# A change to a kernel

A Trainium2 kernel in raw Bass. Each change is traced through the code before it is run; then its result is given, and at the end why.

## The kernel

This version passes the check below. Parts that the changes do not touch are left out, as marked.

~~~python
import concourse.bass as bass
from concourse import mybir
from contextlib import ExitStack
def build(nc, x, src, dst, edge_type_5, etw, wq, bq, wk, bk, wv, bv, wiq, biq, wik, bik, wiv, biv, wo, bo,
          gat_w, gat_a, out):
    f32, bf16, i32 = mybir.dt.float32, mybir.dt.bfloat16, mybir.dt.int32
    ALU, ACT, AX = mybir.AluOpType, mybir.ActivationFunctionType, mybir.AxisListType
    N, F = x.shape
    P = 128
    KC = F // P
    HEADS, HD = 16, F // 16
    HALF = F // 2
    SCALE = HD ** -0.5
    EC = 32
    EP = src.shape[0] // EC
    EG = 4
# ... lines 17 to 19 left out
    TR = 256
    TPM = F // TR
    NRAW, NWT = 6, 6
    STREAM = [wq, wk, wiq, wik, wv, wiv, wo]
# ... lines 24 to 30 stand in the diff
        return tile - tile % TPM
    ctx = ExitStack()
    with ctx:
        def sb(name, shape, dt=f32):
            return ctx.enter_context(nc.sbuf_tensor(name, shape, dt))
        def ps(name):
            return ctx.enter_context(nc.psum_tensor(name, [P, 512], f32))
        def sem(name):
            return ctx.enter_context(nc.semaphore(name))
        raw = sb("raw", [P, NRAW, KC * TR])
        wt = sb("wt", [P, NWT, KC * TR])
        gat_w_sb = sb("gat_w_sb", [P, KC, 2 + F])
        x_nodes = sb("x_nodes", [N, F])
        scratch = sb("scratch", [P, F])
        xT = sb("xT", [P, KC, N])
        qT = sb("qT", [P, KC, N])
        kT = sb("kT", [P, KC, N])
# ... lines 48 to 61 stand in the diff
        ident = sb("ident", [P, P])
        NB = 7
        bias_rows = sb("bias_rows", [NB * KC, P])
# ... lines 65 to 80 stand in the diff
        mask_part = sb("mask_part", [N, N])
        countT = sb("countT", [N, N])
        absentT = sb("absentT", [N, N])
        etw_all = sb("etw_all", [N, 4])
        etw_a = sb("etw_a", [N, 4])
# ... lines 86 to 90 left out
        z_exp = sb("z_exp", [N, N])
# ... lines 92 to 103 stand in the diff
        yT = vT
        x1 = x_nodes
# ... lines 106 to 111 left out
        final = probsT[:, :, :].rearrange("p h n -> p (h n)")[:, 0:F]
        acc = [ps(f"acc{i}") for i in range(2)]
        wide = [ps(f"wide{i}") for i in range(2)]
        misc = [ps(f"misc{i}") for i in range(4)]
# ... lines 116 to 122 stand in the diff
        gat_a_in, out_done = sem("gat_a_in"), sem("out_done")
        wt_ready, tile_done = sem("wt_ready"), sem("tile_done")
        acc_read, wide_read = sem("acc_read"), sem("wide_read")
# ... lines 126 to 135 stand in the diff
        scores_psum, masked_ready, probs_ready, probsT_psum, probsT_ready = (
            sem("scores_psum"), sem("masked_ready"), sem("probs_ready"), sem("probsT_psum"),
            sem("probsT_ready"))
        mix_psum, mixed_ready, oT_psum, oT_ready = (
            sem("mix_psum"), sem("mixed_ready"), sem("oT_psum"), sem("oT_ready"))
        yT_ready, y_psum, var_ready, x1_ready = (
            sem("yT_ready"), sem("y_psum"), sem("var_ready"), sem("x1_ready"))
        wsum_ready, wa_ready, wa_sum_ready, neg_mean_ready, mean_psum, mean_rows_ready, rstd_ready = (
            sem("wsum_ready"), sem("wa_ready"), sem("wa_sum_ready"), sem("neg_mean_ready"),
            sem("mean_psum"), sem("mean_rows_ready"), sem("rstd_ready"))
        h_psum, h_ready, dots_psum, logits_ready, spread_psum, gexp_in, gexp_out, adj_ready = (
            sem("h_psum"), sem("h_ready"), sem("dots_psum"), sem("logits_ready"), sem("spread_psum"),
            sem("gexp_in"), sem("gexp_out"), sem("adj_ready"))
        wa_prod_ready, wa1_ready = sem("wa_prod_ready"), sem("wa1_ready")
# ... lines 150 to 153 left out
        AGG, VEPS, RSTD, NEGM, MHALF, STAT = 0, 2, 3, 4, 5, 96
        ROWSUM, ROWINV, NMAX, DOTS, AL, INV = 32, 48, 64, 80, 84, 86
        def col(c, w=1, p=N):
            return small[0:p, c:c + w]
# ... lines 158 to 164 left out
            return (head % 2) * 2 + head // 8
# ... lines 166 to 172 stand in the diff
            m, t = matrix_of(tile), tile % TPM
            w = STREAM[tile // TPM]
# ... lines 175 to 177 left out
        def load_bands(queue, tile, bands):
            m, slot, rows = matrix_of(tile), tile % NRAW, tile_rows(tile)
            if tile >= NRAW:
                queue.wait_ge(wt_ready, 2 * (tile - NRAW + 1))
            for a in bands:
                to = raw[32 * a:32 * a + 32, slot, :].rearrange("p (c i) -> p c i", c=8)
                if m == T_WO:
                    for g in range(2):
                        i0 = 512 * g + 128 * a
                        queue.dma_start(to[:, :, 128 * g:128 * g + 128], rows[:, :, i0:i0 + 128]
                                        ).then_inc(raw_in[slot], 16)
                else:
                    queue.dma_start(to, rows[:, :, 256 * a:256 * a + 256]).then_inc(raw_in[slot], 16)
        def load_first_half(queue, j, bands):
            rows = wq.rearrange("(A j t b) i -> t j b A i", A=4, j=2, t=TPM, b=32)[0]
            for a in bands:
# ... lines 194 to 217 stand in the diff
                sp.dma_start(out[:, cols], final[:, cols]).then_inc(out_done, 16)
            sp.wait_ge(out_done, 32)
        @block.gpsimd
        def _(pool):
            links = [0]
            def link(ins):
                links[0] += 1
                ins.then_inc(pool_chain, 1)
                pool.wait_ge(pool_chain, links[0])
            link(nc.gpsimd.memset(ident[:, :], 0.0))
            nc.gpsimd.affine_select(out=ident[:, :], in_=ident[:, :], compare_op=ALU.not_equal, fill=1.0,
                                    base=0, pattern=[[-1, P]], channel_multiplier=1).then_inc(ident_ready, 1)
# ... lines 230 to 237 stand in the diff
                               biv.rearrange("(g a k d) -> g k a d", g=2, a=4, k=4)[g]
                               ).then_inc(bias_in, 16)
            pool.dma_start(etw_all[:, :], etw.rearrange("(o n) -> o n", o=1).to_broadcast([N, 4])
                           ).then_inc(etw_in, 16)
            link(nc.gpsimd.memset(later[:, :], 1.0))
# ... lines 243 to 251 stand in the diff
                           allow_small_or_imprecise_dtypes=True)
            nc.gpsimd.affine_select(out=later[:, :], in_=later[:, :], compare_op=ALU.is_gt, fill=0.0,
                                    base=0, pattern=[[1, EP]], channel_multiplier=-1)
# ... lines 255 to 300 stand in the diff
        @block.scalar
        def _(act):
            links = [0]
            def link(ins):
                links[0] += 1
# ... lines 306 to 327 stand in the diff
            dest = {T_WQ: (qT, 0), T_WK: (kT, 1), T_WIQ: (q2T, 4), T_WIK: (k2T, 5), T_WV: (vT, 2)}
            def evacuate(tile, turn):
                act.wait_ge(tile_done, tile + 1)
                m, t = matrix_of(tile), tile % TPM
                to, brow = dest[m]
                for j in range(2):
                    chunk = 4 * j + t if m in BANDED_OUT else 2 * t + j
                    last = nc.scalar.activation(to[:, chunk, :], acc[turn % 2][:, j * N:(j + 1) * N],
                                                ACT.Identity,
# ... lines 337 to 377 stand in the diff
            act.wait_ge(rstd_ready, 1)
# ... lines 379 to 400 left out
        def _(dve):
            links = [0]
            def link(ins):
                links[0] += 1
                ins.then_inc(dve_chain, 1)
                dve.wait_ge(dve_chain, links[0])
            arrived = [0] * NRAW
            def transpose_tile(tile):
# ... lines 409 to 412 left out
                if tile >= NWT:
                    dve.wait_ge(tile_done, tile - NWT + 1)
                for j in range(2):
# ... lines 416 to 422 left out
                        o = wt[:, to, :].rearrange("p (k j c b) -> p j c k b", k=KC, j=2, b=32)[:, j]
# ... lines 424 to 436 stand in the diff
                dve.wait_ge(latest_psum, g + 1)
                nc.vector.tensor_reduce(latest_g[:, g, :], misc[g % 4][0:N, 0:EG * N].rearrange(
                    "p (c n) -> p n c", c=EG), AX.X, ALU.max).then_inc(latest_read, 1)
            def build_mask():
                dve.wait_ge(latest_read, EC // EG)
# ... lines 442 to 451 left out
                for w in range(4):
                    link(nc.vector.tensor_scalar(weight_term[:, :], mask_part[:, :], float(w),
                                                 etw_soft[:, w:w + 1], ALU.is_equal, ALU.mult))
                    ins = nc.vector.tensor_tensor(mask[:, :], mask[:, :], weight_term[:, :], ALU.add)
                    if w < 3:
                        link(ins)
# ... lines 458 to 464 stand in the diff
                        out=probs[:, hh, :], in0=misc[b][0:N, s * N:(s + 1) * N], scalar=SCALE,
                        in1=mask[:, :], op0=ALU.mult, op1=ALU.add)
                link(last)
                heads = probs[:, HEADS_OF[b][0]:HEADS_OF[b][-1] + 1:2, :]
                nc.vector.tensor_reduce(col(NMAX + 4 * b, 4), heads, AX.X, ALU.max, negate=True
                                        ).then_inc(masked_ready, 1)
            def statistics(parts):
                count = 0
                for part in parts:
                    ins = nc.vector.bn_stats(col(STAT + 6 * count, 6), part)
                    count += 1
# ... lines 476 to 482 stand in the diff
            transpose_tile(0)
            def products_with_a(ks):
                for k in ks:
                    dve.wait_ge(gat_w_in[k // 2], 64)
                    if k:
                        dve.wait_ge(wa_ready, k)
                    nc.vector.scalar_tensor_tensor(
                        out=junk[:, :], in0=w_cols[:, k, :], scalar=1.0, in1=gat_a_all[:, 0, :],
                        op0=ALU.mult, op1=ALU.mult, accum_out=wa[:, k, 0:1]).then_inc(wa_ready, 1)
            def divide_mix(g):
                dve.wait_ge(mix_psum, g + 1)
                to = mixed[:, g * HALF:(g + 1) * HALF].rearrange("p (e f a d) -> p e a f d", e=2, f=2, a=4)
                heads = acc[g][0:N, :].rearrange("p (a e f d) -> p e a f d", a=4, e=2, f=2)
                inv = col(ROWINV + 8 * g, 8).rearrange("p (a e f d) -> p e a f d", a=4, e=2, f=1)
                for e in range(2):
                    nc.vector.tensor_tensor(to[:, e], heads[:, e], inv[:, e].to_broadcast([N, 4, 2, 32]),
                                            ALU.mult).then_inc(mixed_ready, 1)
            def evacuate_oT(g):
                dve.wait_ge(oT_psum, g + 1)
                nc.vector.tensor_tensor(
                    oT[:, 4 * g:4 * g + 4, :], misc[g][:, 0:4 * N].rearrange("p (c n) -> p c n", c=4),
                    biasT[:, 6 * KC + 4 * g:6 * KC + 4 * g + 4].rearrange("p (c n) -> p c n", n=1)
                    .to_broadcast([P, 4, N]), ALU.add).then_inc(oT_ready, 1)
            def residual_1(b):
                dve.wait_ge(tile_done, T_WO + 2 * b + 2)
                for i in range(4):
                    chunk = 4 * (i % 2) + 2 * b + i // 2
                    nc.vector.scalar_tensor_tensor(
# ... lines 511 to 571 stand in the diff
            dve.wait_ge(wa1_ready, KC)
            nc.vector.tensor_reduce(wa_sum[:, :], wa.rearrange("p k a -> p a k"), AX.X, ALU.add
# ... lines 574 to 576 left out
            nc.vector.tensor_scalar(col(NEGM), col(AGG), -1.0, None, ALU.mult).then_inc(neg_mean_ready, 1)
# ... lines 578 to 625 left out
        def _(pe):
# ... lines 627 to 630 left out
            for k in range(KC):
                last = nc.tensor.transpose(misc[k // 4][:, (k % 4) * N:(k % 4 + 1) * N],
                                           x_band[:, k * P:(k + 1) * P], ident[0:N, 0:N])
                if k % 4 == 3:
                    last.then_inc(xT_psum, 1)
# ... lines 636 to 643 stand in the diff
                pe.wait_ge(edge_conv, 1)
# ... lines 645 to 650 stand in the diff
                m, slot = matrix_of(tile), tile % NWT
                if turn >= 2:
                    pe.wait_ge(acc_read, turn - 1)
# ... lines 654 to 659 stand in the diff
                                                wt[:, slot, k * TR + j * P:k * TR + (j + 1) * P],
                                                rhs[:, k, :], start=(k == 0), stop=(k == KC - 1))
                last.then_inc(tile_done, 1)
            def row_products(tile, part):
# ... lines 664 to 666 left out
                for i in range(4 * part, 4 * part + 4):
                    k = order[i]
                    if tile == T_WIV and i % 2 == 0:
                        pe.wait_ge(acc_read, T_WV + i // 2 + 1)
                    last = nc.tensor.matmul(wide[t // 2][0:N, (t % 2) * TR:(t % 2 + 1) * TR],
                                            vT[:, k, :], wt[:, slot, k * TR:(k + 1) * TR],
                                            start=(i == 0), stop=(i == KC - 1))
                if part == 1:
                    last.then_inc(tile_done, 1)
# ... lines 676 to 684 stand in the diff
                for j in range(EG):
                    last = nc.tensor.matmul(misc[g % 4][0:N, j * N:(j + 1) * N], src_hot[:, EG * g + j, :],
                                            dst_val[:, EG * g + j, :], start=True, stop=True)
                last.then_inc(latest_psum, 1)
            sources = {T_WQ: xT, T_WK: xT, T_WIQ: qT, T_WIK: kT, T_WV: xT}
            for tile in range(T_WIV):
                if tile == T_WIQ:
                    pe.wait_ge(acc_read, T_WK)
# ... lines 693 to 725 stand in the diff
                                                    q2T[rows, hh // 2, :], k2T[rows, hh // 2, :],
                                                    start=True, stop=True)
                        last.then_inc(scores_psum, 1)
            pe.wait_ge(count_ready, 1)
            def mix_heads(g):
                pe.wait_ge(wide_read, g + 1)
                for hh in range(8 * g, 8 * g + 8):
                    last = nc.tensor.matmul(acc[g][0:N, (hh % 8) * HD:(hh % 8 + 1) * HD],
                                            probsT[:, 4 * bank_of(hh) + slot_of(hh), :],
                                            v2[:, hh * HD:(hh + 1) * HD], start=True, stop=True)
                last.then_inc(mix_psum, 1)
# ... lines 737 to 743 left out
            def project(t, g, js):
# ... lines 745 to 747 left out
                for j in js:
                    i = 2 * (t % 2) + j
                    for k in range(4 * g, 4 * g + 4):
                        at = k * TR + j * P
                        last = nc.tensor.matmul(misc[2 + t // 2][:, i * N:(i + 1) * N],
                                                wt[:, tile % NWT, at:at + P], oT[:, k, :],
                                                start=(i == 0 and k == 0), stop=(k == KC - 1),
# ... lines 755 to 778 stand in the diff
# ... lines 779 to 785 left out
            def graph_products(part, ks):
                cols = slice(0, TR) if part == 0 else slice(TR, 2 + PIECES[0].stop)
                for k in ks:
                    last = nc.tensor.matmul(acc[part][0:N, 0:cols.stop - cols.start], yT[:, k, :],
# ... lines 790 to 866 left out
~~~

## The check

Each version is built for the chip and then run in the instruction-level simulator with its race detector on. The run must end, and the outputs must be finite and agree with the reference within bounds. A version can fail by a data race, a semaphore race, a deadlock, NaN or inf, wrong values, a read of memory that it has not written, or a refusal by the build. The simulator fills memory that was never written with NaN and refuses most reads of bytes that still belong to an earlier tile.

## Change 1, to the kernel above

~~~diff
--- before.py
+++ after.py
@@ -24,7 +24,8 @@
     TILES = TPM * len(STREAM)
     T_WQ, T_WK, T_WIQ, T_WIK, T_WV, T_WIV, T_WO = [TPM * m for m in range(7)]
     BANDED_OUT = (T_WQ, T_WK, T_WV, T_WO)
-    GAT_W_AFTER = (T_WIV + 1, T_WIV + 3, T_WO + 1, T_WO + 3)
+    GAT_W_AFTER = (12, 15, 18, 21)
+    BANK_ORDER = (0, 2, 1, 3)
     HALVED_LOADS = 1
     EVEN_BANDS, ODD_BANDS = (0, 1), (2, 3)
     def matrix_of(tile):
@@ -48,14 +49,13 @@
         vT = sb("vT", [P, KC, N])
         q2T = sb("q2T", [P, KC, N])
         k2T = sb("k2T", [P, KC, N])
-        v2 = sb("v2", [N, F])
-        probs = sb("probs", [N, HEADS, N])
-        probsT = sb("probsT", [N, HEADS, N])
-        mixed = sb("mixed", [N, F])
+        probs_all = sb("probs", [P, HEADS, N])
+        probsT_all = sb("probsT", [P, HEADS, N])
+        v2_mixed = sb("v2_mixed", [P, 2, F])
         gat_a_all = sb("gat_a_all", [P, 2, F])
-        wsum = sb("wsum", [P, F])
+        wsum = sb("wsum", [P, 3 * P])
         wa_sum = sb("wa_sum", [P, 2])
-        wa_prod = sb("wa_prod", [P, F])
+        wa_prod = sb("wa_prod", [P, 2, F])
         ones = sb("ones", [P, N])
         mean_rows = sb("mean_rows", [P, N])
         logit_parts = sb("logit_parts", [N, 4])
@@ -65,16 +65,18 @@
         biasT = sb("biasT", [P, NB * KC])
         small = sb("small", [P, 256])
         edge_rows_i = sb("edge_rows_i", [2 * EC, 3, EP], i32)
-        edge_rows = sb("edge_rows", [2 * EC, 3, EP])
-        edge_cols = sb("edge_cols", [EP, 3, EC])
+        edge_rows = sb("edge_rows", [EC, 3, EP])
+        edge_cols = sb("edge_cols", [EP, 4, EC])
         edge_work = sb("edge_work", [EP, 5, EC])
-        key_weights = sb("key_weights", [2 * EC, EP], bf16)
-        own_chunk = sb("own_chunk", [2 * EC, EC])
+        keys_bf = sb("keys_bf", [2 * EC, EP], bf16)
+        own_weight = sb("own_weight", [2 * EC, EC], bf16)
         later = sb("later", [EP, EP])
         node_ids = sb("node_ids", [EP, N])
         chunk_base = sb("chunk_base", [EP, EC])
         diag3 = sb("diag3", [N, N])
-        latest_g = sb("latest_g", [N, EC // EG, N])
+        latest_all = sb("latest_g", [P, EC // EG, N])
+        latest_g = latest_all[0:N, :, :]
+        apart = latest_all[0:EP, 0:4, :]
         latest = sb("latest", [N, N])
         latest_i = sb("latest_i", [N, N], i32)
         mask = sb("mask", [N, N])
@@ -92,12 +94,15 @@
         attention = sb("attention", [N, N])
         wa = gat_w_sb[:, :, 0:2]
         w_cols = gat_w_sb[:, :, 2:2 + F]
-        region = gat_w_sb[:, :, :].rearrange("p k n -> p (k n)").bitcast(bf16)
-        key_rows = region[0:2 * EC, 0:EC * EP]
-        at = EC * EP
-        src_hot = region[0:EP, at:at + EC * N].rearrange("p (c n) -> p c n", c=EC)
-        dst_hot = region[0:EP, at + EC * N:at + 2 * EC * N].rearrange("p (c n) -> p c n", c=EC)
-        dst_val = region[0:EP, at + 2 * EC * N:at + 3 * EC * N].rearrange("p (c n) -> p c n", c=EC)
+        def as_hot(t):
+            return t.bitcast(bf16)[0:EP, 0:EC * N].rearrange("p (c n) -> p c n", c=EC)
+        src_hot = as_hot(probs_all[:, :, :].rearrange("p h n -> p (h n)"))
+        dst_hot = as_hot(probsT_all[:, :, :].rearrange("p h n -> p (h n)"))
+        dst_val = as_hot(v2_mixed[:, :, :].rearrange("p a n -> p (a n)"))
+        probs = probs_all[0:N, :, :]
+        probsT = probsT_all[0:N, :, :]
+        v2 = v2_mixed[0:N, 0, :]
+        mixed = v2_mixed[0:N, 1, :]
         x_band = scratch[0:N, :]
         junk = scratch
         oT = qT
@@ -116,7 +121,7 @@
         z_banks = (wide[0], wide[1], misc[3], misc[2])
         sums_banks = (misc[0], misc[3])
         raw_in = [sem(f"raw_in{i}") for i in range(NRAW)]
-        x_in, bias_in, natural_in = sem("x_in"), sem("bias_in"), sem("natural_in")
+        x_in, bias_in = sem("x_in"), sem("bias_in")
         edge_in, edge_low_in, etw_in = sem("edge_in"), sem("edge_low_in"), sem("etw_in")
         first_in = [[sem(f"first_in{tile}{j}") for j in range(2)] for tile in range(HALVED_LOADS)]
         gat_w_in = [sem(f"gat_w_in{g}") for g in range(4)]
@@ -126,10 +131,10 @@
         x_band_ready = sem("x_band_ready")
         ident_ready, xT_psum, xT_ready, bias_psum, bias_ready = (
             sem("ident_ready"), sem("xT_psum"), sem("xT_ready"), sem("bias_psum"), sem("bias_ready"))
-        pool_const, edge_conv, edge_psum, edge_cols_ready, keys_placed = (
-            sem("pool_const"), sem("edge_conv"), sem("edge_psum"), sem("edge_cols_ready"), sem("keys_placed"))
-        keys_psum, keys_compared, kept_ready, hot_ready, val_ready = (
-            sem("keys_psum"), sem("keys_compared"), sem("kept_ready"), sem("hot_ready"), sem("val_ready"))
+        pool_const, edge_conv, edge_psum, edge_cols_ready = (
+            sem("pool_const"), sem("edge_conv"), sem("edge_psum"), sem("edge_cols_ready"))
+        keys_psum, keys_compared, src_hot_ready, dst_hot_ready, val_ready = (
+            sem("keys_psum"), sem("keys_compared"), sem("src_hot_ready"), sem("dst_hot_ready"), sem("val_ready"))
         latest_psum, latest_read, count_psum, count_ready = (
             sem("latest_psum"), sem("latest_read"), sem("count_psum"), sem("count_ready"))
         etw_pre, etw_ln, mask_ready = sem("etw_pre"), sem("etw_ln"), sem("mask_ready")
@@ -166,7 +171,7 @@
         def slot_of(head):
             return (head // 2) % 4
         HEADS_OF = [[hh for hh in range(HEADS) if bank_of(hh) == b] for b in range(4)]
-        HEAD_ORDER = [hh for b in range(4) for hh in HEADS_OF[b]]
+        HEAD_ORDER = [hh for b in BANK_ORDER for hh in HEADS_OF[b]]
         def quarter(t, n):
             return t[0:N, 0:4 * n].rearrange("p (c n) -> p c n", c=4)
         def tile_rows(tile):
@@ -194,24 +199,23 @@
                 to = raw[32 * a:32 * a + 32, 0, :].rearrange("p (A j i) -> p j A i", A=4, j=2)
                 queue.dma_start(to[:, j], rows[j, :, :, 256 * a:256 * a + 256]
                                 ).then_inc(first_in[0][j], 16)
+        def load_gat_w(queue, g, bands):
+            gw = gat_w.rearrange("(a k b) n -> a b k n", a=4, k=KC)
+            for a in bands:
+                queue.dma_start(w_cols[32 * a:32 * a + 32, 2 * g:2 * g + 2, :],
+                                gw[a, :, 2 * g:2 * g + 2, :]).then_inc(gat_w_in[g], 16)
+        def load(queue, tile, bands):
+            load_bands(queue, tile, bands)
+            if tile in GAT_W_AFTER:
+                load_gat_w(queue, GAT_W_AFTER.index(tile), bands)
         block = ctx.enter_context(nc.Block())
         @block.sync
         def _(sp):
-            def load_gat_w(g):
-                if g == 0:
-                    sp.wait_ge(count_psum, 1)
-                    sp.wait_ge(latest_psum, EC // EG)
-                gw = gat_w.rearrange("(a k b) n -> a b k n", a=4, k=KC)
-                for a in range(4):
-                    sp.dma_start(w_cols[32 * a:32 * a + 32, 2 * g:2 * g + 2, :],
-                                 gw[a, :, 2 * g:2 * g + 2, :]).then_inc(gat_w_in[g], 16)
-            sp.dma_start(x_nodes[:, :], x).then_inc(x_in, 16)
+            sp.dma_start(x_nodes[0:N // 2, :], x[0:N // 2, :]).then_inc(x_in, 16)
             for j in range(2):
                 load_first_half(sp, j, EVEN_BANDS)
             for tile in range(HALVED_LOADS, TILES):
-                load_bands(sp, tile, EVEN_BANDS)
-                if tile in GAT_W_AFTER:
-                    load_gat_w(GAT_W_AFTER.index(tile))
+                load(sp, tile, EVEN_BANDS)
             for half in range(2):
                 sp.wait_ge(final_ready, half + 1)
                 cols = OUT_PARTS[half]
@@ -230,8 +234,9 @@
             for m, b in enumerate((bq, bk, bv, bo)):
                 pool.dma_start(bias_rows[KC * m:KC * m + KC, :].rearrange("k (a d) -> k a d", a=4),
                                b.rearrange("(a k d) -> k a d", a=4, k=KC)).then_inc(bias_in, 16)
-            pool.dma_start(bias_rows[KC * 5:KC * 6, :], bik.rearrange("(k p) -> k p", p=P)
-                           ).then_inc(bias_in, 16)
+            for m, b in ((4, biq), (5, bik)):
+                pool.dma_start(bias_rows[KC * m:KC * m + KC, :], b.rearrange("(k p) -> k p", p=P)
+                               ).then_inc(bias_in, 16)
             for g in range(2):
                 pool.dma_start(bias_rows[KC * 6 + 4 * g:KC * 6 + 4 * g + 4, :]
                                .rearrange("k (a d) -> k a d", a=4),
@@ -243,9 +248,8 @@
             link(nc.gpsimd.memset(diag3[:, :], 0.0))
             nc.gpsimd.memset(ones[:, :], 1.0)
             nc.gpsimd.memset(small[:, MHALF:MHALF + 1], -0.5)
-            link(nc.gpsimd.memset(key_weights[:, :], 1.0))
-            nc.gpsimd.memset(key_weights[0:EC, :], float(N))
-            nc.gpsimd.tensor_tensor(own_chunk[:, :], ident[0:2 * EC, 0:EC], ident[0:2 * EC, EC:2 * EC], ALU.add)
+            link(nc.gpsimd.tensor_copy(own_weight[:, :], ident[0:2 * EC, EC:2 * EC]))
+            link(nc.gpsimd.tensor_scalar(own_weight[0:EC, :], ident[0:EC, 0:EC], float(N), None, ALU.mult))
             nc.gpsimd.iota(node_ids[:, :], pattern=[[1, N]], base=0, channel_multiplier=0,
                            allow_small_or_imprecise_dtypes=True)
             nc.gpsimd.iota(chunk_base[:, :], pattern=[[4, EC]], base=3, channel_multiplier=0,
@@ -255,46 +259,47 @@
             nc.gpsimd.affine_select(out=diag3[:, :], in_=diag3[:, :], compare_op=ALU.not_equal, fill=3.0,
                                     base=0, pattern=[[-1, N]], channel_multiplier=1).then_inc(pool_const, 1)
             pool.wait_ge(edge_in, 48)
-            nc.gpsimd.tensor_copy(edge_rows[0:EC, :, :], edge_rows_i[0:EC, :, :]).then_inc(edge_conv, 1)
-            pool.wait_ge(edge_conv, 1)
+            link(nc.gpsimd.tensor_copy(edge_rows[:, :, :], edge_rows_i[0:EC, :, :]))
             pool.wait_ge(edge_low_in, 16)
-            nc.gpsimd.tensor_copy(edge_rows[EC:2 * EC, 0, :], edge_rows_i[EC:2 * EC, 0, :]).then_inc(edge_conv, 1)
-            pool.wait_ge(edge_conv, 2)
+            nc.gpsimd.tensor_copy(keys_bf[:, :], edge_rows_i[:, 0, :]).then_inc(edge_conv, 1)
             pool.wait_ge(pool_const, 1)
-            nc.gpsimd.tensor_tensor(key_rows.rearrange("p (c e) -> p c e", c=EC),
-                                    edge_rows[:, 0:1, :].to_broadcast([2 * EC, EC, EP]),
-                                    own_chunk[:, :].rearrange("p (c e) -> p c e", e=1)
-                                    .to_broadcast([2 * EC, EC, EP]), ALU.mult).then_inc(keys_placed, 1)
             pool.wait_ge(edge_cols_ready, 1)
-            for k, hot in enumerate((src_hot, dst_hot)):
-                link(nc.gpsimd.tensor_tensor(hot, node_ids[:, :].rearrange("p (c n) -> p c n", c=1)
-                                        .to_broadcast([EP, EC, N]),
-                                        edge_cols[:, k, :].rearrange("p (c n) -> p c n", n=1)
-                                        .to_broadcast([EP, EC, N]), ALU.subtract))
-                nc.gpsimd.tensor_scalar(hot, hot, 0.0, None, ALU.is_equal).then_inc(hot_ready, 1)
-            pool.wait_ge(hot_ready, 2)
-            pool.wait_ge(kept_ready, 1)
+            link(nc.gpsimd.tensor_scalar(edge_work[:, 2, :], edge_cols[:, 2, :], 0.0, 4.0, ALU.is_equal,
+                                         ALU.mult))
+            link(nc.gpsimd.tensor_tensor(edge_work[:, 2, :], edge_work[:, 2, :], edge_cols[:, 2, :], ALU.add))
+            nc.gpsimd.tensor_tensor(edge_work[:, 3, :], edge_work[:, 2, :], chunk_base[:, :], ALU.add)
+            link(nc.gpsimd.tensor_tensor(src_hot, node_ids[:, :].rearrange("p (c n) -> p c n", c=1)
+                                         .to_broadcast([EP, EC, N]),
+                                         edge_cols[:, 0, :].rearrange("p (c n) -> p c n", n=1)
+                                         .to_broadcast([EP, EC, N]), ALU.subtract))
+            nc.gpsimd.tensor_scalar(src_hot, src_hot, 0.0, None, ALU.is_equal).then_inc(src_hot_ready, 1)
+            pool.dma_start(gat_a_all[:, :, :].rearrange("p a n -> p (a n)"), gat_a.to_broadcast([P, 2 * F])
+                           ).then_inc(gat_a_in, 16)
+            pool.wait_ge(keys_compared, EC // EG)
+            link(nc.gpsimd.tensor_scalar(edge_work[:, 4, :], edge_work[:, 1, :], 0.5, None, ALU.is_lt))
+            link(nc.gpsimd.tensor_tensor(edge_work[:, 4, :], edge_work[:, 4, :], edge_work[:, 3, :], ALU.mult))
+            pool.wait_ge(dst_hot_ready, EC // EG)
             nc.gpsimd.tensor_tensor(dst_val, dst_hot,
                                     edge_work[:, 4, :].rearrange("p (c n) -> p c n", n=1)
                                     .to_broadcast([EP, EC, N]), ALU.mult).then_inc(val_ready, 1)
-            pool.dma_start(gat_a_all[:, :, :].rearrange("p a n -> p (a n)"), gat_a.to_broadcast([P, 2 * F])
-                           ).then_inc(gat_a_in, 16)
             pool.wait_ge(gat_a_in, 16)
-            for g in range(4):
-                pool.wait_ge(gat_w_in[g], 64)
-                for k in (2 * g, 2 * g + 1):
-                    if k:
-                        pool.wait_ge(wa1_ready, k)
-                    nc.gpsimd.tensor_tensor(wa_prod[:, :], w_cols[:, k, :], gat_a_all[:, 1, :], ALU.mult
-                                            ).then_inc(wa_prod_ready, 1)
-                    if k == 0:
-                        continue
-                    first = w_cols[:, 0, :] if k == 1 else wsum[:, :]
-                    ins = nc.gpsimd.tensor_tensor(wsum[:, :], first, w_cols[:, k, :], ALU.add)
-                    if k < KC - 1:
-                        link(ins)
-                    else:
-                        ins.then_inc(wsum_ready, 1)
+            for k in range(KC):
+                if k % 2 == 0:
+                    pool.wait_ge(gat_w_in[k // 2], 64)
+                if k == 2:
+                    pool.wait_ge(mask_ready, 1)
+                if k >= 2:
+                    pool.wait_ge(wa1_ready, k - 1)
+                nc.gpsimd.tensor_tensor(wa_prod[:, k % 2, :], w_cols[:, k, :], gat_a_all[:, 1, :], ALU.mult
+                                        ).then_inc(wa_prod_ready, 1)
+                if k == 0:
+                    continue
+                first = w_cols[:, 0, 0:3 * P] if k == 1 else wsum[:, :]
+                ins = nc.gpsimd.tensor_tensor(wsum[:, :], first, w_cols[:, k, 0:3 * P], ALU.add)
+                if k < KC - 1:
+                    link(ins)
+                else:
+                    ins.then_inc(wsum_ready, 1)
             for turn in range(2):
                 pool.wait_ge(var_ready, turn + 1)
                 nc.gpsimd.tensor_tensor(col(RSTD), col(VEPS), col(MHALF), ALU.pow).then_inc(rstd_ready, 1)
@@ -306,22 +311,20 @@
                 ins.then_inc(act_chain, 1)
                 act.wait_ge(act_chain, links[0])
             nc.scalar.preload_act_table_set("natural_log_exp_and_others")
-            load_first_half(act, 0, ODD_BANDS)
-            act.dma_start(bias_rows[KC * 4:KC * 5, :], biq.rearrange("(k p) -> k p", p=P)
-                          ).then_inc(natural_in, 16)
-            load_first_half(act, 1, ODD_BANDS)
+            act.dma_start(x_nodes[N // 2:N, :], x[N // 2:N, :]).then_inc(x_in, 16)
+            for j in range(2):
+                load_first_half(act, j, ODD_BANDS)
+            for tile in range(HALVED_LOADS, 3):
+                load(act, tile, ODD_BANDS)
+            for g in range(2):
+                act.wait_ge(xT_psum, g + 1)
+                nc.scalar.activation(xT[:, 4 * g:4 * g + 4, :], misc[g][:, 0:4 * N].rearrange(
+                    "p (c n) -> p c n", c=4), ACT.Copy).then_inc(xT_ready, 1)
+            load(act, 3, ODD_BANDS)
             for k, e in enumerate((src, dst, edge_type_5)):
                 act.dma_start(edge_rows_i[0:EC, k, :], e.rearrange("(c e) -> c e", c=EC)).then_inc(edge_in, 16)
             act.dma_start(edge_rows_i[EC:2 * EC, 0, :], dst.rearrange("(c e) -> c e", c=EC)
                           ).then_inc(edge_low_in, 16)
-            for tile in range(HALVED_LOADS, 3):
-                load_bands(act, tile, ODD_BANDS)
-            for g in range(2):
-                act.wait_ge(xT_psum, g + 1)
-                nc.scalar.activation(xT[:, 4 * g:4 * g + 4, :], misc[g][:, 0:4 * N].rearrange(
-                    "p (c n) -> p c n", c=4), ACT.Copy).then_inc(xT_ready, 1)
-            for tile in range(3, NRAW):
-                load_bands(act, tile, ODD_BANDS)
             act.wait_ge(bias_psum, 1)
             nc.scalar.activation(biasT[:, :], misc[2][:, 0:NB * KC], ACT.Copy).then_inc(bias_ready, 1)
             act.wait_ge(bias_ready, 1)
@@ -337,41 +340,67 @@
                                                 bias=biasT[:, KC * brow + chunk:KC * brow + chunk + 1])
                 last.then_inc(acc_read, 1)
             def exps(b):
-                act.wait_ge(masked_ready, b + 1)
+                act.wait_ge(masked_ready, BANK_ORDER.index(b) + 1)
                 for hh in HEADS_OF[b]:
                     nc.scalar.activation(probs[:, hh, :], probs[:, hh, :], ACT.Exp,
                                          bias=col(NMAX + 4 * b + slot_of(hh)),
                                          accum_out=col(ROWSUM + hh)).then_inc(probs_ready, 1)
             def add_up(k):
                 act.wait_ge(wa_prod_ready, k + 1)
-                nc.scalar.activation(wa_prod[:, :], wa_prod[:, :], ACT.Copy, accum_out=wa[:, k, 1:2]
-                                     ).then_inc(wa1_ready, 1)
+                nc.scalar.activation(wa_prod[:, k % 2, :], wa_prod[:, k % 2, :], ACT.Copy,
+                                     accum_out=wa[:, k, 1:2]).then_inc(wa1_ready, 1)
+            def place_dst(g):
+                for j in range(EG):
+                    last = nc.scalar.activation(apart[:, j, :], node_ids[:, :], ACT.Square, scale=-1.0,
+                                                bias=edge_cols[:, 1, EG * g + j:EG * g + j + 1])
+                link(last)
+                ins = nc.scalar.activation(dst_hot[:, EG * g:EG * g + EG, :], apart, ACT.Relu, scale=-1.0, bias=1.0)
+                ins.then_inc(dst_hot_ready, 1)
+                act.wait_ge(dst_hot_ready, g + 1)
+            def evacuate_probsT(banks):
+                for b in banks:
+                    act.wait_ge(probsT_psum, BANK_ORDER.index(b) + 1)
+                    nc.scalar.activation(probsT[:, 4 * b:4 * b + 4, :], quarter(misc[b], N), ACT.Copy
+                                         ).then_inc(probsT_ready, 1)
+            def evacuate_v2(half):
+                act.wait_ge(tile_done, T_WIV + 2 * half + 2)
+                nc.scalar.activation(v2[:, half * HALF:(half + 1) * HALF], wide[half][0:N, :], ACT.Copy
+                                     ).then_inc(wide_read, 1)
             for tile in range(T_WIV):
                 evacuate(tile, tile)
-                load_bands(act, tile + NRAW, ODD_BANDS)
-                if tile == TPM:
+                if tile == 0:
+                    load(act, 4, ODD_BANDS)
+                if tile < 15:
+                    load(act, tile + 5, ODD_BANDS)
+                if tile >= 14:
+                    load(act, tile + 6, ODD_BANDS)
+                if tile == 3:
+                    act.wait_ge(edge_psum, 1)
+                    nc.scalar.activation(edge_cols[:, :, :], misc[3][0:EP, 0:4 * EC].rearrange(
+                        "p (k c) -> p k c", k=4), ACT.Copy).then_inc(edge_cols_ready, 1)
+                    act.wait_ge(edge_cols_ready, 1)
+                    act.wait_ge(pool_const, 1)
+                if 4 <= tile < 4 + EC // EG:
+                    place_dst(tile - 4)
+                if tile == 12:
                     act.wait_ge(etw_pre, 1)
                     link(nc.scalar.activation(etw_a[:, :], etw_a[:, :], ACT.Exp))
                     nc.scalar.activation(etw_a[:, :], etw_a[:, :], ACT.Ln, bias=1.0).then_inc(etw_ln, 1)
-                if tile == T_WV + 1:
-                    add_up(0)
-                if tile > T_WV:
-                    exps(tile - T_WV - 1)
+                if tile in (17, 18):
+                    add_up(tile - 17)
+            exps(0)
+            load(act, T_WO + 2, ODD_BANDS)
+            exps(2)
+            load(act, T_WO + 3, ODD_BANDS)
+            evacuate_probsT((0, 2))
+            evacuate_v2(0)
+            exps(1)
             exps(3)
-            load_bands(act, T_WIV + NRAW, ODD_BANDS)
-            add_up(1)
-            for b in range(4):
-                act.wait_ge(probsT_psum, b + 1)
-                nc.scalar.activation(probsT[:, 4 * b:4 * b + 4, :], quarter(misc[b], N), ACT.Copy
-                                     ).then_inc(probsT_ready, 1)
             add_up(2)
-            load_bands(act, T_WIV + 1 + NRAW, ODD_BANDS)
-            for half in range(2):
-                act.wait_ge(tile_done, T_WIV + 2 * half + 2)
-                nc.scalar.activation(v2[:, half * HALF:(half + 1) * HALF], wide[half][0:N, :], ACT.Copy
-                                     ).then_inc(wide_read, 1)
-                add_up(3 + half)
-            for k in range(5, KC):
+            evacuate_probsT((1, 3))
+            add_up(3)
+            evacuate_v2(1)
+            for k in range(4, KC):
                 add_up(k)
             act.wait_ge(mean_psum, 1)
             nc.scalar.activation(mean_rows[:, :], misc[1][:, 0:N], ACT.Copy).then_inc(mean_rows_ready, 1)
@@ -424,13 +453,14 @@
                     nc.vector.transpose(o, i).then_inc(wt_ready, 1)
             def compare_keys(g):
                 dve.wait_ge(keys_psum, g + 1)
-                if g:
-                    dve.wait_ge(keys_compared, g)
+                if g >= 2:
+                    dve.wait_ge(keys_compared, g - 1)
+                at = (g % 2) * EG * EP
                 for j in range(EG):
                     c = EG * g + j
                     last = nc.vector.scalar_tensor_tensor(
-                        out=junk[0:EP, j * EP:(j + 1) * EP], in0=misc[g % 4][0:EP, j * EP:(j + 1) * EP],
-                        scalar=edge_work[:, 0, c:c + 1], in1=later[:, :], op0=ALU.is_equal, op1=ALU.mult,
+                        out=junk[0:EP, at + j * EP:at + (j + 1) * EP], in0=misc[g % 4][0:EP, j * EP:(j + 1) * EP],
+                        scalar=edge_cols[:, 3, c:c + 1], in1=later[:, :], op0=ALU.is_equal, op1=ALU.mult,
                         accum_out=edge_work[:, 1, c:c + 1])
                 last.then_inc(keys_compared, 1)
             def read_latest(g):
@@ -458,7 +488,7 @@
                     else:
                         ins.then_inc(mask_ready, 1)
             def mask_scores(b):
-                dve.wait_ge(scores_psum, b + 1)
+                dve.wait_ge(scores_psum, BANK_ORDER.index(b) + 1)
                 for hh in HEADS_OF[b]:
                     s = slot_of(hh)
                     last = nc.vector.scalar_tensor_tensor(
@@ -476,7 +506,7 @@
                 link(ins)
                 link(nc.vector.bn_aggr(col(AGG, 2), small[0:N, STAT:STAT + 6 * count]))
                 nc.vector.tensor_scalar(col(VEPS), col(AGG + 1), EPS, None, ALU.add).then_inc(var_ready, 1)
-            dve.wait_ge(x_in, 16)
+            dve.wait_ge(x_in, 32)
             nc.vector.tensor_copy(x_band[:, :].rearrange("p (k a d) -> p a k d", k=KC, a=4),
                                   x_nodes[:, :].rearrange("p (a k d) -> p a k d", k=KC, a=4)
                                   ).then_inc(x_band_ready, 1)
@@ -511,61 +541,57 @@
                         out=yT[:, chunk, :], in0=misc[2 + b][:, i * N:(i + 1) * N],
                         scalar=biasT[:, 3 * KC + chunk:3 * KC + chunk + 1], in1=xT[:, chunk, :],
                         op0=ALU.add, op1=ALU.add).then_inc(yT_ready, 1)
-            def edge_columns():
-                dve.wait_ge(etw_in, 16)
-                nc.vector.scalar_tensor_tensor(out=etw_a[:, :], in0=etw_all[:, :], scalar=-1.0,
-                                               in1=etw_all[:, :], op0=ALU.mult, op1=ALU.min).then_inc(etw_pre, 1)
-                dve.wait_ge(edge_psum, 1)
-                nc.vector.tensor_copy(edge_cols[:, :, :], misc[3][0:EP, 0:3 * EC].rearrange(
-                    "p (k c) -> p k c", k=3)).then_inc(edge_cols_ready, 1)
-                dve.wait_ge(edge_cols_ready, 1)
-                dve.wait_ge(pool_const, 1)
-                nc.vector.scalar_tensor_tensor(out=edge_work[:, 0, :], in0=edge_cols[:, 0, :], scalar=float(N),
-                                               in1=edge_cols[:, 1, :], op0=ALU.mult, op1=ALU.add)
-                link(nc.vector.tensor_scalar(edge_work[:, 2, :], edge_cols[:, 2, :], 0.0, 4.0, ALU.is_equal,
-                                             ALU.mult))
-                link(nc.vector.tensor_tensor(edge_work[:, 2, :], edge_work[:, 2, :], edge_cols[:, 2, :], ALU.add))
-                link(nc.vector.tensor_tensor(edge_work[:, 3, :], edge_work[:, 2, :], chunk_base[:, :], ALU.add))
+            def invert_rowsums(g):
+                for b in (g, g + 2):
+                    dve.wait_ge(probs_ready, 4 * BANK_ORDER.index(b) + 4)
+                link(nc.vector.reciprocal(col(ROWINV + 8 * g, 8), col(ROWSUM + 8 * g, 8)))
             for tile in range(1, TILES):
                 transpose_tile(tile)
-                if tile == T_WO + 1:
-                    dve.wait_ge(probs_ready, HEADS)
-                    link(nc.vector.reciprocal(col(ROWINV, HEADS), col(ROWSUM, HEADS)))
+                if tile == 2:
+                    dve.wait_ge(etw_in, 16)
+                    nc.vector.scalar_tensor_tensor(out=etw_a[:, :], in0=etw_all[:, :], scalar=-1.0,
+                                                   in1=etw_all[:, :], op0=ALU.mult, op1=ALU.min
+                                                   ).then_inc(etw_pre, 1)
+                    dve.wait_ge(xT_ready, 2)
+                if tile == 7:
+                    dve.wait_ge(edge_cols_ready, 1)
+                    dve.wait_ge(pool_const, 1)
+                if 7 <= tile < 11:
+                    compare_keys(2 * (tile - 7))
+                    compare_keys(2 * (tile - 7) + 1)
+                if tile == 16:
+                    dve.wait_ge(keys_compared, EC // EG)
                     dve.wait_ge(gat_a_in, 16)
-                    products_with_a((0,))
-                    divide_mix(0)
-                    evacuate_oT(0)
-                if tile == 2:
-                    edge_columns()
-                    dve.wait_ge(xT_ready, 2)
-                if 5 <= tile < 9:
-                    compare_keys(2 * (tile - 5))
-                if 5 <= tile < 8:
-                    compare_keys(2 * (tile - 5) + 1)
-                if tile == 9:
-                    compare_keys(7)
-                    dve.wait_ge(keys_compared, EC // EG)
-                    nc.vector.scalar_tensor_tensor(out=edge_work[:, 4, :], in0=edge_work[:, 1, :],
-                                                   scalar=0.5, in1=edge_work[:, 3, :], op0=ALU.is_lt,
-                                                   op1=ALU.mult).then_inc(kept_ready, 1)
-                if 15 <= tile < 19:
-                    read_latest(2 * (tile - 15))
-                    read_latest(2 * (tile - 15) + 1)
-                if tile == 18:
+                if tile in (16, 17):
+                    products_with_a((tile - 16,))
+                if 18 <= tile < 22:
+                    read_latest(2 * (tile - 18))
+                    read_latest(2 * (tile - 18) + 1)
+                if tile == 21:
                     dve.wait_ge(count_psum, 1)
                     nc.vector.tensor_copy(countT[:, :], wide[0][0:N, 0:N]).then_inc(count_ready, 1)
                     dve.wait_ge(count_ready, 1)
                     nc.vector.tensor_scalar(absentT[:, :], countT[:, :], 0.5, NEG, ALU.is_lt, ALU.mult)
                     build_mask()
                     dve.wait_ge(mask_ready, 1)
-                if tile == T_WIV:
-                    for b in range(4):
-                        mask_scores(b)
-            products_with_a((1, 2))
+                    mask_scores(0)
+                    mask_scores(2)
+                if tile == 22:
+                    mask_scores(1)
+                    mask_scores(3)
+                if tile == 24:
+                    invert_rowsums(0)
+                    divide_mix(0)
+                if tile == 25:
+                    evacuate_oT(0)
+                    products_with_a((2,))
+                if tile == 26:
+                    products_with_a((3,))
+                    invert_rowsums(1)
             divide_mix(1)
-            products_with_a((3,))
+            products_with_a((4,))
             evacuate_oT(1)
-            products_with_a((4, 5, 6, 7))
+            products_with_a((5, 6, 7))
             residual_1(0)
             residual_1(1)
             dve.wait_ge(wa_ready, KC)
@@ -636,8 +662,7 @@
             for _ in range(WARM_UP[1]):
                 nc.tensor.matmul(misc[3][:, 0:P], ident[:, :], ident[:, :], start=True, stop=True)
             def transpose_biases():
-                pe.wait_ge(bias_in, 16 * 7)
-                pe.wait_ge(natural_in, 16)
+                pe.wait_ge(bias_in, 16 * 8)
                 nc.tensor.transpose(misc[2][:, 0:NB * KC], bias_rows[:, :], ident[0:NB * KC, 0:NB * KC]
                                     ).then_inc(bias_psum, 1)
             def transpose_edges():
@@ -645,6 +670,8 @@
                 for k in range(3):
                     last = nc.tensor.transpose(misc[3][0:EP, k * EC:(k + 1) * EC], edge_rows[0:EC, k, :],
                                                ident[0:EC, 0:EC])
+                last = nc.tensor.matmul(misc[3][0:EP, 3 * EC:4 * EC], keys_bf[:, :], own_weight[:, :],
+                                        start=True, stop=True)
                 last.then_inc(edge_psum, 1)
             def column_products(tile, rhs):
                 turn = tile
@@ -654,6 +681,8 @@
                 for j in range(2):
                     pe.wait_ge(wt_ready, 2 * tile + j + 1)
                     for k in range(KC):
+                        if tile == 1 and j == 1 and k == 0:
+                            transpose_biases()
                         if tile == 0 and j == 0 and k % 4 == 0:
                             pe.wait_ge(xT_ready, k // 4 + 1)
                         last = nc.tensor.matmul(acc[turn % 2][:, j * N:(j + 1) * N],
@@ -676,9 +705,12 @@
             def spread_keys(g):
                 if g >= 4:
                     pe.wait_ge(keys_compared, g - 3)
-                nc.tensor.matmul(misc[g % 4][0:EP, 0:EG * EP], key_weights[:, :],
-                                 key_rows[:, g * EG * EP:(g + 1) * EG * EP],
-                                 start=True, stop=True).then_inc(keys_psum, 1)
+                for j in range(EG):
+                    c = EG * g + j
+                    last = nc.tensor.matmul(misc[g % 4][0:EP, j * EP:(j + 1) * EP],
+                                            own_weight[:, c:c + 1].to_broadcast([2 * EC, EP]), keys_bf[:, :],
+                                            start=True, stop=True)
+                last.then_inc(keys_psum, 1)
             def latest_edges(g):
                 if g >= 4:
                     pe.wait_ge(latest_read, g - 3)
@@ -693,33 +725,31 @@
                 if tile == T_WIK:
                     pe.wait_ge(acc_read, T_WIQ)
                 column_products(tile, sources[matrix_of(tile)])
-                if tile == 0:
-                    transpose_biases()
-                if tile == 1:
+                if tile == 3:
                     transpose_edges()
-                if tile == 3:
-                    pe.wait_ge(keys_placed, 1)
+                if tile == 4:
                     pe.wait_ge(edge_cols_ready, 1)
                     pe.wait_ge(bias_ready, 1)
-                if 3 <= tile < 7:
-                    spread_keys(2 * (tile - 3))
-                    spread_keys(2 * (tile - 3) + 1)
-                if tile == 12:
-                    pe.wait_ge(val_ready, 1)
-                    pe.wait_ge(hot_ready, 2)
-                    pe.wait_ge(keys_compared, EC // EG)
-                if 12 <= tile < 16:
-                    latest_edges(2 * (tile - 12))
-                    latest_edges(2 * (tile - 12) + 1)
+                if 4 <= tile < 8:
+                    spread_keys(2 * (tile - 4))
+                    spread_keys(2 * (tile - 4) + 1)
                 if tile == 13:
+                    pe.wait_ge(src_hot_ready, 1)
+                    pe.wait_ge(dst_hot_ready, EC // EG)
                     for c in range(EC):
                         last = nc.tensor.matmul(wide[0][0:N, 0:N], dst_hot[:, c, :], src_hot[:, c, :],
                                                 start=(c == 0), stop=(c == EC - 1))
                     last.then_inc(count_psum, 1)
-                if tile == T_WV + 1:
+                if tile == 14:
+                    pe.wait_ge(val_ready, 1)
+                    pe.wait_ge(keys_compared, EC // EG)
+                if 14 <= tile < 18:
+                    latest_edges(2 * (tile - 14))
+                    latest_edges(2 * (tile - 14) + 1)
+                if tile == 18:
                     pe.wait_ge(acc_read, T_WV)
                     pe.wait_ge(latest_read, EC // EG)
-                    for b in range(4):
+                    for b in BANK_ORDER:
                         for hh in HEADS_OF[b]:
                             rows = slice(HD * (hh % 2), HD * (hh % 2) + HD)
                             last = nc.tensor.matmul(misc[b][0:N, slot_of(hh) * N:(slot_of(hh) + 1) * N],
@@ -755,24 +785,27 @@
                                                 skip_group_check=True)
                 if g == 1:
                     last.then_inc(tile_done, 1)
+            def transpose_probs(banks):
+                for b in banks:
+                    for hh in HEADS_OF[b]:
+                        pe.wait_ge(probs_ready, HEAD_ORDER.index(hh) + 1)
+                        last = nc.tensor.transpose(misc[b][0:N, slot_of(hh) * N:(slot_of(hh) + 1) * N],
+                                                   probs[:, hh, :], ident[0:N, 0:N])
+                    last.then_inc(probsT_psum, 1)
             for tile in (T_WIV, T_WIV + 1):
                 row_products(tile, 0)
                 row_products(tile, 1)
-            pe.wait_ge(masked_ready, 4)
-            for b in range(4):
-                for hh in HEADS_OF[b]:
-                    pe.wait_ge(probs_ready, HEAD_ORDER.index(hh) + 1)
-                    last = nc.tensor.transpose(misc[b][0:N, slot_of(hh) * N:(slot_of(hh) + 1) * N],
-                                               probs[:, hh, :], ident[0:N, 0:N])
-                last.then_inc(probsT_psum, 1)
+            transpose_probs((0, 2))
             row_products(T_WIV + 2, 0)
             row_products(T_WIV + 2, 1)
-            pe.wait_ge(probsT_ready, 4)
+            pe.wait_ge(probsT_ready, 2)
             mix_heads(0)
             row_products(T_WIV + 3, 0)
+            transpose_probs((1, 3))
             transpose_mixed(0)
             row_products(T_WIV + 3, 1)
             pe.wait_ge(oT_ready, 1)
+            pe.wait_ge(probsT_ready, 4)
             project(0, 0, (0, 1))
             mix_heads(1)
             project(1, 0, (0, 1))
~~~

### Trace

1. Hunks in diff order.
- Constants: `GAT_W_AFTER = (12, 15, 18, 21)`, new `BANK_ORDER = (0, 2, 1, 3)`.
- Buffers: `probs_all`, `probsT_all`, `v2_mixed` on P partitions; `wsum` narrowed to 3*P; `wa_prod` doubled; `edge_cols` gets a fourth plane; `keys_bf`, `own_weight` replace `key_weights`, `own_chunk`; `apart` overlays `latest_g`.
- Overlays: `src_hot` on probs, `dst_hot` on probsT, `dst_val` on v2_mixed, no longer on gat_w_sb.
- Semaphores: `natural_in`, `keys_placed`, `kept_ready`, `hot_ready` go; `src_hot_ready`, `dst_hot_ready` come.
- Loads: x split over SP and ACT; gat_w split over both; biq moves to Pool.
- Pool: new key constants, edge work, `src_hot`, two-slot `wa_prod`.
- ACT: `edge_cols` evacuation, `place_dst`, new load and exp order.
- DVE: two-slot `junk`, bank order, rowsums inverted by halves.
- PE: bias transpose inside tile 1, key matmuls, probability transposes by halves.

2. Space and bounds. c=8 gives KC=8, F=1024. wsum shrinks by 2560 bytes, wa_prod grows by 4096, edge_cols by 128, own_weight saves 64: about +1.6 KB. Taking N=96 and EP=99, the listed large buffers come to about 196 KB, the rest about 16 KB, against about 212,800 bytes usable. A hot view needs EC*N*2 = 64N bytes; probs holds 16*N*4 = 64N, and `v2_mixed` holds 8192. `apart` is four rows of N from eight.

3. Load counts. T_WIV=20, T_WO=24, TILES=28. ACT issues 0, 1, 2, 3 early; 4 and 5 at tile 0; t+5 up to 19 at tile 14; t+6 from 20 at tile 14 to 25 at tile 19; then 26 and 27. None is missing or repeated. Load 20 at tile 14 waits `wt_ready` 30, tiles 0..14, all already multiplied. Load 25 waits 40. Load 27 waits 44, tile 21; that transpose needs only `tile_done` 16 and load 21, issued at ACT tile 15. gat_w group g gets two bands from each queue, 4*16=64, matching `pool.wait_ge(gat_w_in[k // 2], 64)`. `x_in` reaches 32, which DVE awaits. `bias_in` has 4+2+2=8 DMAs, matching `16 * 8`. Waiting for the full sum respects the Trainium skill's DMA page: only the full count shows that the data has landed.

4. Start. Could the bias transpose inside tile 1 stall? ACT waits `bias_psum` before evacuation, but PE tiles 0 and 1 need no `acc_read` (`turn >= 2`), and the loads they need are already issued. The transpose sits at j=1, k=0, between groups, in misc[2]. It closes.

5. Keys. `own_weight` first copies ident[0:64, 32:64], identity in rows 32..63 and zeros above; after a link rows 0..31 become N times identity. `keys_bf` holds src above dst, after `edge_in` 48 and `edge_low_in` 16. The matmul into misc[3] columns 96..127 gives N*src+dst per edge. `spread_keys` broadcasts one weight column over EP, so every output row holds chunk c's keys. Both operands are bf16 and the small integers are exact. Each matmul starts its own group; a later start clears bits and leaves data. `edge_conv` is raised after the linked constants and edge_rows, so `transpose_edges` reads written bytes.

6. Key ring. PE spreads 0,1 after tile 4 up to 6,7 after tile 7; group 4 waits `keys_compared` 1. DVE compares 0,1 at tile 7, whose transpose needs `tile_done` 2; 2,3 at tile 8; 4,5 at tile 9 after PE tile 6; 6,7 at tile 10. No cycle. Is `junk` overwritten early? For g>=2 the wait is g-1, so group g-2 has completed; halves start at 0 and `EG * EP`.

7. One-hots. ACT forms (dst-n)^2, then Relu(1-that): 1 on equality, else 0 for integers. The link separates Square from Relu, and waiting `dst_hot_ready` g+1 protects `apart`. `node_ids` is covered by `act.wait_ge(pool_const, 1)`. Pool waits eight `dst_hot_ready` and eight `keys_compared` before `dst_val`; edge_work plane 3 precedes the linked `src_hot` work. The plane-4 steps are linked. The arithmetic equals the removed DVE form.

8. Overlay lifetimes. `src_hot` and `dst_val` are last read by `latest_edges`; `latest_psum`, then DVE's `latest_read` 8, precede `mask_scores`, which first overwrites probs. `dst_hot` is read by count and by Pool: `count_psum` and `val_ready` lead through DVE's `masked_ready` to ACT, which writes probsT and v2 only after that. latest_g is written after `latest_psum`, and PE waited all `dst_hot_ready` first. gat_w no longer shares these bytes, so dropping its two waits is sound.

9. Latest and scores. PE groups 0..7 follow tiles 14..17; g=4 waits `latest_read` 1, given at DVE tile 18 (needs `tile_done` 13). DVE tile 21 reads 6,7 after PE tile 17, whose `latest_read` 4 came at DVE tile 19. Scores follow PE tile 18 once `latest_read` is 8. `mask_scores(0)` and `(2)` wait 1 and 2 in `scores_psum`; banks 1 and 3 wait 3 and 4. PE's row products also wait `count_ready`, met at DVE tile 21.

10. Halves of the heads. Bank 0 holds even heads 0..7, bank 2 odd heads 0..7, so `invert_rowsums(0)` waits 4 and 8 and covers columns 0..7; g=1 waits 12 and 16. Could dropping `masked_ready` 4 let PE hit a bank DVE reads? A head's `probs_ready` follows its own bank's `masked_ready`, and the other banks are separate. `mix_heads(0)` needs banks 0 and 2, both counted by `probsT_ready` 2. misc[0] is reused by `transpose_mixed(0)` after that; misc[2] by `project` after 4.

11. Tail deadlock test. DVE blocks at tile 24 on `mix_psum` 1. PE needs wt tile 22 (transposed), `probsT_ready` 2 and `wide_read` 1; ACT gives them after exps(0), exps(2), with `tile_done` 22. Row 23 needs wt 23, transposed before 24. `probs_ready` 16 comes from ACT with `masked_ready` 3, 4 from DVE tile 22. DVE transposes 25, 26, 27, needing `tile_done` 20, 21, 22. `divide_mix(1)` needs `wide_read` 2, after `tile_done` 24 from row 23, which needs no later DVE step.

12. `wa_prod`. Pool writes slots 0 and 1 freely; k=2 waits `wa1_ready` 1, k=3 waits 2. ACT does add_up(0), (1) at tiles 17, 18, and add_up(2) after exps(3), by when `mask_ready` has released Pool. Pool reaches k=0 through `dst_hot_ready` 8 from ACT tile 11, before ACT's first wait on it. No cycle.

13. `wsum` keeps 384 columns. Its readers and the value of PIECES are left out, so whether a reader goes past 384 cannot be settled here; nothing printed contradicts the width.

14. Weighing: no printed path fails. The riskiest access is the first write of probs over `src_hot`; `latest_read` 8 before `build_mask` closes it. What remains is the unseen reader of `wsum`. The forecast is a pass.

Verdict before the run: it passes the check (chance of passing: 85 in 100).

### Result

The version passed the check. It also gave the right result on a Trainium2 chip.

## Why change 1 passed

A near version failed with a data race:

~~~text
RaceCondition: Serialization hazard (Pool instruction with Q7 core 2 writing SBUF partitions 32-47 then Pool instruction with Q7 core 0 writing SBUF partitions 32-47): the earlier instruction is Pool instruction #20 and engine Pool is only synchronized with Pool instructions through #18 when the current instruction issues; two Q7 cores both reading, or both writing, the same 16 SBUF partitions at the same time can corrupt data and hang the Pool engine (seen on trn2 hardware). Make the Pool engine wait for the earlier instruction's completion before it issues the current one.
Earlier instruction:
[cut]
~~~

From that version to this one:

~~~diff
--- before.py
+++ after.py
@@ -249,6 +249,6 @@
             nc.gpsimd.memset(ones[:, :], 1.0)
             nc.gpsimd.memset(small[:, MHALF:MHALF + 1], -0.5)
-            nc.gpsimd.tensor_scalar(own_weight[0:EC, :], ident[0:EC, 0:EC], float(N), None, ALU.mult)
-            nc.gpsimd.tensor_copy(own_weight[EC:2 * EC, :], ident[EC:2 * EC, EC:2 * EC])
+            link(nc.gpsimd.tensor_copy(own_weight[:, :], ident[0:2 * EC, EC:2 * EC]))
+            link(nc.gpsimd.tensor_scalar(own_weight[0:EC, :], ident[0:EC, 0:EC], float(N), None, ALU.mult))
             nc.gpsimd.iota(node_ids[:, :], pattern=[[1, N]], base=0, channel_multiplier=0,
                            allow_small_or_imprecise_dtypes=True)
@@ -260,5 +260,5 @@
                                     base=0, pattern=[[-1, N]], channel_multiplier=1).then_inc(pool_const, 1)
             pool.wait_ge(edge_in, 48)
-            nc.gpsimd.tensor_copy(edge_rows[:, :, :], edge_rows_i[0:EC, :, :])
+            link(nc.gpsimd.tensor_copy(edge_rows[:, :, :], edge_rows_i[0:EC, :, :]))
             pool.wait_ge(edge_low_in, 16)
             nc.gpsimd.tensor_copy(keys_bf[:, :], edge_rows_i[:, 0, :]).then_inc(edge_conv, 1)
@@ -796,5 +796,4 @@
                 row_products(tile, 0)
                 row_products(tile, 1)
-            pe.wait_ge(masked_ready, 4)
             transpose_probs((0, 2))
             row_products(T_WIV + 2, 0)
~~~

The change could most easily have broken where the Pool engine builds `own_weight`. The near version filled the lower half with `tensor_copy(own_weight[EC:2 * EC, :], ...)`. That operand starts at partition 32, so its core 0 serves partitions 32-47. The unlinked memsets of `ones` and `small` shortly before it start at 0, so their core 2 serves those same partitions.

The message names core 2, then core 0, both writing 32-47, with Pool synchronized only through #18. The pair itself is cut from the message. That copy is the only Pool compute instruction of the near version that starts at 32, so it is the later one; the earlier is one of the two memsets, and `small`, the second of them, fits #20. The other two hunks of the repair start no Pool operand at 32 and do not bear on this fault.

This version writes `tensor_copy(own_weight[:, :], ident[0:2 * EC, EC:2 * EC])` from partition 0, so each core keeps its own partitions. The column slice puts identity in rows 32-63 and zeros above. A linked `tensor_scalar`, also starting at 0, then fills rows 0-31. No unlinked neighbour changes the core map. The rule is the message's; the GPSIMD page adds that program order does not order the cores against each other.

The old kernel did start at 32, in `edge_rows[EC:2 * EC, 0, :]`, but `pool.wait_ge(edge_conv, 1)` before it and `pool.wait_ge(edge_conv, 2)` after it protected that copy. Here `keys_bf` is written from partition 0 in one instruction.

The trace in hindsight. Step 5 came closest: it followed both `own_weight` writes and their link for the values, but never asked which Q7 core serves which partitions, so the risk shown by the near version was left unclosed. In steps 3, 6, 8, 11 and 12 the waits recount correctly: load 27 waits 44, compare group g waits g-1, the reuse of probs follows `latest_read` 8. Step 2 took sizes that are not printed, and step 13 rested on the left-out `wsum` readers and PIECES. The pass, and the right result on the chip, settle the `wsum` width doubt.

To carry over. When a change adds Pool compute instructions on part of a tile, compare each operand's start partition with its unsynchronized Pool neighbours: where both write or both read, a start at 32 beside a start at 0 that reaches past partition 31 puts two Q7 cores on the same 16 partitions, and such a pair needs a wait or an explicit drain between them, or the same start partition.
